# A change to a kernel

A Trainium2 kernel in raw Bass. Each change is traced through the code before it is run; then its result is given, and at the end why.

## The inputs

From the reference program:

~~~python
kernel_name = 'mk_metaformer_d1_conv_nchw768_r4_93a065'
~~~

The reference program's inputs, by name, type and shape:

~~~text
x: float32 [8, 192, 16, 16]
L0_conv_Wq: float32 [192, 192]
L0_conv_Wk: float32 [192, 192]
L0_conv_Wv: float32 [192, 192]
L0_conv_Wb: float32 [192, 12]
L0_conv_Wo: float32 [192, 192]
L0_ffn_gate_w: float32 [8, 192]
L0_ffn_gate_b: float32 [8]
L0_ffn_w_fc: float32 [8, 768, 192]
L0_ffn_b_fc: float32 [8, 768]
L0_ffn_w_proj: float32 [8, 192, 768]
L0_ffn_b_proj: float32 [8, 192]
~~~

## The kernel

This version passes the check below. Parts that the changes do not touch are left out, as marked.

~~~python
from contextlib import ExitStack
import concourse.bass as bass
from concourse import mybir
B, C, L = 8, 192, 256
TP = 128
NT = B * L // TP
H, D, CH = 12, 16, 16
NC = L // CH
HC = C // 2
KVW = 2 * H * D
QBW = H * D + H
E, HID = 8, 768
HB = HID // 128
ID0, MS0, MU0, MP0, BM0, TB0 = 0, 128, 160, 192, 194, 290
# ... lines 15 to 25 left out
DM0 = US0 + 1
HM0 = DM0 + ST
CW = HM0 + C // 3
# ... lines 29 to 42 stand in the diff
    ds = bass.ds
    ctx = ExitStack()
    with ctx:
        def sb(name, shape, dt=f32):
            return ctx.enter_context(nc.sbuf_tensor(name, shape, dt))
# ... lines 48 to 50 left out
        def sem(name):
            semaphores.append(held_by[0].enter_context(nc.semaphore(name)))
            return semaphores[-1]
        s_cst = sem("s_cst")
        def sem2(name):
            return [sem(f"{name}{u}") for u in range(2)]
        def dram(name, shape, dt=f32):
# ... lines 58 to 64 left out
        cst = sb("cst", [128, CW])
        ident = cst[:, ID0:ID0 + 128]
        x_sb = sb("x_sb", [128, NT, C])
        r_sb = sb("r_sb", [128, NT, C])
        st_sb = sb("st_sb", [128, NT, 6])
        mean = sb("mean", [128, NT])
# ... lines 71 to 79 stand in the diff
        ps = ctx.enter_context(nc.psum_tensor("ps", [128, 8, 512], f32))
        w_up = [sb(f"w_up{k}", [128, E, HID], f16) for k in range(5)]
        pjh = sb("pjh", [128, E, HB * C], f16)
# ... lines 83 to 103 left out
        def sbb(name, shape, dt=f32):
            return bridge.enter_context(nc.sbuf_tensor(name, shape, dt))
        DEEP = 2
        last_n = sbb("last_n", [128, CH, LH, CH])
        last_m = sbb("last_m", [128, CH, LH, CH])
        prod = sbb("prod", [128, LH * CH * CH // 4])
        spare = w_up[4][:, E - 3:E, :].rearrange("p e n -> p (e n)").bitcast(f32)
        nw = [spare[:, u * C:(u + 1) * C].rearrange("p (a r i) -> p a r i", a=3, r=4) for u in range(2)]
        ptw = [spare[:, 2 * (u + 1) * C:2 * (u + 2) * C].rearrange("p (a r i) -> p a r i", a=3, r=4) for u in range(2)]
        mtc = [sbb(f"mtc{v}", [128, H, CH]) for v in range(DEEP)]
        kvt = [sbb(f"kvt{v}", [128, H, 2 * D]) for v in range(DEEP)]
        qt = [sbb(f"qt{v}", [128, H, D]) for v in range(DEEP)]
        pt = [sbb(f"pt{v}", [128, H, 2 * CH]) for v in range(DEEP)]
        ld_m, ld_kv, ld_q, ld_p = ([ctx.enter_context(nc.semaphore(f"{n}{v}")) for v in range(DEEP)]
# ... lines 118 to 124 stand in the diff
                              d_n[8 * q:8 * q + 8, :, :].rearrange("t (c i) w -> (t c) i w", i=CH)
                              [:, :, g * LH * CH:(g + 1) * LH * CH]).then_inc(done, 16)
        lanes_in = [half[:, first:last, :].rearrange("p e n -> p (e n)")[:, 0:2 * LH * CH * CH].bitcast(f32)
                    .rearrange("p (i h j) -> p i h j", i=CH, h=LH)
                    for half, first, last in ((pjh, 0, 3), (pjl, E - 3, E))]
        inverses = [lanes_in[1], last_m]
        def load_inverse(eng, c):
            at = c % (NT // QT) * B
            for g in range(HS):
                eng.dma_start(mtc[c % DEEP][:, g * LH:(g + 1) * LH, :].rearrange("p h j -> p (h j)"),
                              inverses[c // (NT // QT)][LP * g + at:LP * g + at + B, :, :, :]
                              .rearrange("p i h j -> p i (h j)")).then_inc(ld_m[c % DEEP], 16)
        def load_kv(eng, c):
            eng.dma_start(kvt[c % DEEP][:, :, :].rearrange("p h d -> p (h d)"), d_kv[c, :, :]).then_inc(ld_kv[c % DEEP], 16)
        def load_q(eng, c):
# ... lines 140 to 157 stand in the diff
        s_bn = sem("s_bn")
        s_dv = sem("s_dv")
        s_eps = sem("s_eps")
        started = [0]
        def start_at_one(eng, end=None):
            end = len(semaphores) if end is None else end
            for s in semaphores[started[0]:end]:
                eng.sem_inc(s, ONE)
            started[0] = end
        def by_constant(eng, *values):
# ... lines 168 to 170 left out
            eng.wait_ge(s_cst, 16)
        def norm_statistics(chain, eps, lo, hi):
            me, mo = st_sb[:, lo:hi, 1], st_sb[:, lo:hi, 4]
            mn, ta, tb = mean[:, lo:hi], tmpa[:, lo:hi], tmpb[:, lo:hi]
            chain(nc.vector.tensor_tensor(mn, me, mo, ALU.add))
            chain(nc.vector.tensor_scalar(mn, mn, 0.5, None, ALU.mult))
            chain(nc.vector.tensor_tensor(ta, me, mn, ALU.subtract))
            chain(nc.vector.tensor_tensor(ta, ta, ta, ALU.mult))
# ... lines 179 to 197 stand in the diff
            tw = [sbm(f"tw{u}", [128, 2, C]) for u in range(2)]
            tTh = [sbm(f"tTh{u}", [HC, 2, 2, TP], f16) for u in range(2)]
            tTl = [sbm(f"tTl{u}", [HC, 2, 2, TP], f16) for u in range(2)]
            wqkvb_sb = sbm("wqkvb_sb", [HC, 2, KVW + QBW])
            wqh = sbm("wqh", [HC, 2, KVW + QBW], f16)
            wql = sbm("wql", [HC, 2, KVW + QBW], f16)
            kvw = [sbm(f"kvw{u}", [128, 2, H, 2 * D]) for u in range(3)]
            qw = [sbm(f"qw{u}", [128, 2, H, D]) for u in range(3)]
            qn = [sbm(f"qn{u}", [128, 2, H, 2 * D]) for u in range(2)]
            sqw = [sbm(f"sqw{u}", [128, 2, 2 * H, D]) for u in range(2)]
# ... lines 208 to 233 stand in the diff
                    for part, (lo, hi) in enumerate(PARTS):
                        sp.dma_start(x_sb[:, lo:hi, :], x.rearrange("p (t c) -> p t c", t=NT)[:, lo:hi, :])\
                            .then_inc(s_x[part], 16)
                        if part == 0:
                            sp.dma_start(wqkvb_sb[:, :, :], wqkvb.rearrange("p (a n) -> p a n", a=2)).then_inc(s_w, 16)
                            sp.dma_start(cst[:, :], consts).then_inc(s_cst, 16)
                    sp.dma_start(wo_sb[:, :, :], wo.rearrange("p (a n) -> p a n", a=2)).then_inc(s_wo, 16)
                    def store_kvq(b):
                        sp.wait_ge(kn_done, b + 1)
                        sp.dma_start(d_kv[2 * b:2 * b + 2, :, :].rearrange("t p c -> p t c"),
                                     kvw[b % 3][:, :, :, :].rearrange("p t h d -> p t (h d)")).then_inc(st_kv[b % 3], 16)
                        sp.wait_ge(q_in, b + 1)
# ... lines 246 to 278 left out
                def _(pool):
                    nc.gpsimd.memset(eps_c[:, :], -0.5).then_inc(s_eps, 1)
                    for u in range(2):
                        nc.gpsimd.memset(qn[u][:, :, :, :], 0.0).then_inc(pads, 1)
                    def unit_lanes(q):
                        lanes = (lane_m, last_m)[q]
                        nc.gpsimd.memset(lanes[:, :, :, :], 0.0).then_inc(pads, 1)
                        pool.wait_ge(pads, 2 + (CH + 1) * q + 1)
                        for j in range(CH):
                            nc.gpsimd.memset(lanes[:, j, :, j], 1.0).then_inc(pads, 1)
                    def residual(b):
# ... lines 290 to 319 stand in the diff
                    nc.scalar.activation(early_s[:, :], eps_c[0:1, 0:1], ACT.Silu)
                    act.wait_ge(s_w, 16)
                    nc.scalar.activation(wqh[:, :, :], wqkvb_sb[:, :, :], ACT.Copy, scale=WSCALE)
                    nc.scalar.activation(wqkvb_sb[:, :, :], wqkvb_sb[:, :, :], ACT.Copy, scale=WSCALE).then_inc(wq_high, 1)
                    def out_tT(b):
                        act.wait_ge(tT_filled, b + 1)
                        if b >= 2:
                            act.wait_ge(qb_done, 2 * b - 2)
                        nc.scalar.activation(tTh[b % 2][:, :, :, :].rearrange("p a b n -> p (a b n)"),
                                             ps[0:HC, 0, :], ACT.Copy).then_inc(tT_high, 1)
                    def out_kvq(b, j):
                        u = b % 3
                        act.wait_ge(kv_done, 2 * b + j + 1)
                        if j == 0 and b >= 3:
                            act.wait_ge(st_kv[u], 16 * (b // 3))
                            act.wait_ge(st_q[u], 16 * (b // 3))
                            act.wait_ge(kT_filled, 2 * b - 4)
                        nc.scalar.activation(kvw[u][:, j, :, :].rearrange("p h d -> p (h d)"),
                                             ps[:, 2, 0:KVW], ACT.Silu, scale=1.0 / WSCALE).then_inc(kv_out, 1)
# ... lines 339 to 351 stand in the diff
                    def out_kqT(b, j):
                        if b:
                            act.wait_ge(g_done[j], b)
                        act.wait_ge(kT_filled, 2 * b + j + 1)
                        nc.scalar.activation(kqT[j][:, :, 0, :], ps[:, 1, 0:3 * TP].rearrange("p (a n) -> p a n", a=3),
                                             ACT.Copy).then_inc(kT_out, 1)
# ... lines 358 to 391 stand in the diff
                    def chain(ins):
                        count[0] += 1
                        ins.then_inc(s_dv, 1)
                        dve.wait_ge(s_dv, count[0])
                    def moments(part):
                        lo, hi = PARTS[part]
                        dve.wait_ge(s_x[part], 16)
                        for t in range(lo, hi):
                            last = nc.vector.bn_stats(st_sb[:, t, :], x_sb[:, t, :])
                        last.then_inc(s_bn, 1)
                        dve.wait_ge(s_bn, part + 1)
# ... lines 403 to 414 stand in the diff
                        last.then_inc(t_ready, 1)
                    def low_t(b):
                        u = b % 2
                        dve.wait_ge(tT_high, b + 1)
                        if b >= 2:
                            dve.wait_ge(qb_done, 2 * b - 2)
                        nc.vector.tensor_tensor(tTl[u][:, :, :, :].rearrange("p a b n -> p (a b n)"), ps[0:HC, 0, :],
                                                tTh[u][:, :, :, :].rearrange("p a b n -> p (a b n)"), ALU.subtract)\
                            .then_inc(tT_out, 1)
# ... lines 424 to 437 stand in the diff
                        nc.vector.tensor_tensor(kvw[b % 3][:, :, :, 0:D], kvw[b % 3][:, :, :, 0:D],
                                                rnw[u][:, :, 0:H].unsqueeze(3).broadcast_to([128, 2, H, D]), ALU.mult)
                        if b >= 2:
                            dve.wait_ge(qT_filled, 2 * b - 2)
                            dve.wait_ge(q_in, b - 1)
# ... lines 443 to 503 stand in the diff
                    def token_transposes(b):
                        pe.wait_ge(t_ready, b + 1)
                        if b:
# ... lines 507 to 514 left out
                        last.then_inc(tT_filled, 1)
# ... lines 516 to 549 left out
                                                       qn[b % 2][:, j, 4 * a:4 * a + 4, :].rearrange("p h d -> p (h d)"), ident)
                        last.then_inc(qT_filled, 1)
                    def score(b, j):
# ... lines 553 to 565 stand in the diff
                    token_transposes(0)
                    token_transposes(1)
                    pe.wait_ge(wq_low, 1)
# ... lines 569 to 604 left out
        with ExitStack() as scan:
            def sbs(name, shape, dt=f32):
                return scan.enter_context(nc.sbuf_tensor(name, shape, dt))
            def of(name):
                return ctx.enter_context(nc.semaphore(name))
# ... lines 610 to 622 left out
            fcs = [x_sb[:, :, :].rearrange("p t c -> p (t c)"), sbs("fcs1", [128, 3 * HID])]
            pjs = [sbs(f"pjs{w}", [128, HB * C]) for w in range(2)]
            fs_first = of("fs_first")
            fs_ld = [of(f"fs_ld{w}") for w in range(2)]
# ... lines 627 to 634 stand in the diff
                of("oh_done"), of("ol_done"), of("y_done"), of("y_out"), of("bn_done"))
            state = ps[:, 0:4, 0:C]
            def expert_in(eng, e):
                w = e % 2
                landed = fs_first if e == 1 else fs_ld[w]
                if e >= 2:
                    eng.wait_ge(fs_hi, 4 * (e - 1))
                    eng.wait_ge(fs_lo, 3 * (e - 1))
                eng.dma_start(fcs[w][:, 0:HID], wfc[e, 0:128, :]).then_inc(landed, 16)
                eng.dma_start(fcs[w][0:64, HID:2 * HID], wfc[e, 128:C, :]).then_inc(landed, 16)
                eng.dma_start(fcs[w][64:128, HID:2 * HID], wfc[e, 0:64, :]).then_inc(landed, 16)
                eng.dma_start(fcs[w][:, 2 * HID:3 * HID], wfc[e, 64:C, :]).then_inc(landed, 16)
                eng.dma_start(pjs[w][:, :], wproj[e, :, :]).then_inc(landed, 16)
            with nc.Block() as block:
                @block.sync
                def _(sp):
# ... lines 651 to 655 left out
                    def kv_q_in(c):
# ... lines 657 to 659 left out
                        sp.wait_ge(qx_done, c - DEEP + 1)
# ... lines 661 to 664 left out
                    for c in range(NC - 2):
                        if c == 6:
                            sp.dma_start(gts[:, :, :], gate.rearrange("p (a n) -> p a n", a=2)).then_inc(s_gt, 16)
                            sp.dma_start(bq[:, :], bias).then_inc(s_gt, 16)
                        if c + 3 < NC:
                            kv_q_in(c + 3)
                        if c + 2 == NC - 2:
                            sp.wait_ge(end_p, 32)
                        sp.wait_ge(o_done, c + 1)
# ... lines 674 to 680 stand in the diff
                def _(pool):
                    def spread(dst, src, done):
                        for a in range(2):
# ... lines 684 to 686 left out
                        last.then_inc(done, 1)
                    nc.gpsimd.memset(zero[:, :], 0.0).then_inc(zu, 1)
                    for c in range(NC):
# ... lines 690 to 694 left out
                        if c == 0:
                            expert_in(pool, 0)
                            pool.wait_ge(wo_h, 1)
                            nc.gpsimd.tensor_tensor(wol[:, :, :], wo_sb[:, :, :], woh[:, :, :], ALU.subtract)\
                                .then_inc(wo_l, 1)
                            pool.wait_ge(last_ld, 16 * HS)
# ... lines 701 to 707 stand in the diff
                        ins.then_inc(g_prep, 1)
                        pool.wait_ge(g_prep, done[0])
                    pool.wait_ge(s_gt, 32)
                    chain(nc.gpsimd.tensor_copy(gth[:, :, :], gts[:, :, :]))
                    chain(nc.gpsimd.tensor_tensor(gtl[:, :, :], gts[:, :, :], gth[:, :, :], ALU.subtract))
# ... lines 713 to 721 left out
                        chain(nc.gpsimd.memset(xb[u][64:66, :], 1.0))
                @block.vector
                def _(dve):
# ... lines 725 to 740 stand in the diff
                            dve.wait_ge(end_n, 32)
                            dve.wait_ge(end_p, 32)
                        if i % 2 == 0:
                            dve.wait_ge(fs_hi, 4 * e + 2)
                            nc.vector.scalar_tensor_tensor(w_up[3][:, e, :], fcs[w][:, 0:HID], WSCALE, w_up[0][:, e, :],
                                                           ALU.mult, ALU.subtract).then_inc(fs_lo, 1)
                        else:
                            dve.wait_ge(fs_hi, 4 * e + 4)
                            nc.vector.scalar_tensor_tensor(w_up[4][0:64, e, :], fcs[w][0:64, HID:2 * HID], WSCALE,
                                                           w_up[1][0:64, e, :], ALU.mult, ALU.subtract).then_inc(fs_lo, 1)
                            nc.vector.scalar_tensor_tensor(pjl[:, e, :], pjs[w][:, :], WSCALE, pjh[:, e, :],
                                                           ALU.mult, ALU.subtract).then_inc(fs_lo, 1)
# ... lines 753 to 768 left out
                    for c in range(NC):
# ... lines 770 to 774 left out
                        nc.vector.tensor_tensor(uo[u][:, :], ub[u][:, :, :].rearrange("p h d -> p (h d)"), ps[:, 5, 0:C],
                                                ALU.subtract).then_inc(u_done, 1)
# ... lines 777 to 780 left out
                        if c + 1 < NC:
                            dve.wait_ge(ku_done, c + 1)
                            if c:
                                dve.wait_ge(o_done, c)
                            nc.vector.tensor_tensor(
# ... lines 786 to 791 stand in the diff
                            y_in(c - 1)
                    o_low(NC - 1)
# ... lines 794 to 799 left out
                    def chain(ins):
                        count[0] += 1
                        ins.then_inc(mv2, 1)
                        dve.wait_ge(mv2, count[0])
# ... lines 804 to 807 left out
                def _(act):
# ... lines 809 to 822 left out
                    def spread_q(c):
# ... lines 824 to 827 left out
                        for a in range(2):
                            last = nc.scalar.activation(qx[u][:, :, a, :].rearrange("p g (h d) -> p g h d", d=D),
                                                        qt[v][:, :, :].rearrange("p (g h) d -> p g h d", g=HG), ACT.Copy,
                                                        scale=cst[:, MP0 + a:MP0 + a + 1])
# ... lines 832 to 855 left out
                    def expert_high(i):
                        e, w = i // 2, i // 2 % 2
                        if i % 2 == 0:
# ... lines 859 to 862 left out
                            for k in range(2):
                                nc.scalar.activation(w_up[k][:, e, :], fcs[w][:, k * HID:(k + 1) * HID], ACT.Copy,
                                                     scale=WSCALE).then_inc(fs_hi, 1)
# ... lines 866 to 893 left out
                def _(pe):
                    def first(c):
# ... lines 896 to 901 left out
                    def w_and_u(c, u, n):
# ... lines 903 to 908 left out
                        for h in range(H):
                            for g in range(4):
                                rows = slice(32 * g, 32 * g + 32)
# ... lines 912 to 929 left out
                    def w_state(c, u, n):
# ... lines 931 to 934 left out
                        for g in range(HG):
                            for bb in range(4):
                                rows = slice(32 * bb, 32 * bb + 32)
# ... lines 938 to 940 left out
                    def k_u(c, u, n):
                        pe.wait_ge(u_done, c + 1)
                        pe.wait_ge(kx_done, c + 1)
                        for g in range(HG):
                            for bb in range(4):
                                rows = slice(32 * bb, 32 * bb + 32)
# ... lines 947 to 951 left out
                    def output(c, u, n):
# ... lines 953 to 956 left out
                        for g in range(HG):
                            for bb in range(4):
                                rows = slice(32 * bb, 32 * bb + 32)
# ... lines 960 to 963 left out
                        for h in range(H):
                            for w in range(4):
                                rows = slice(32 * w, 32 * w + 32)
# ... lines 967 to 1030 left out
        def sbr(name, shape, dt=f32):
            return route.enter_context(nc.sbuf_tensor(name, shape, dt))
# ... lines 1033 to 1054 left out
        before = sbr("before", [128, 2, E, E])
# ... lines 1056 to 1067 left out
        with nc.Block() as block:
# ... lines 1069 to 1090 left out
            def _(dve):
# ... lines 1092 to 1120 left out
                def chain(ins):
                    count[0] += 1
                    ins.then_inc(s_rt, 1)
                    dve.wait_ge(s_rt, ONE + count[0])
                def wide(ap):
                    return ap.unsqueeze(2).broadcast_to([128, NT, E])
                first = cst[:, TB0:TB0 + E].unsqueeze(1).broadcast_to([128, NT, E])
# ... lines 1128 to 1287 left out
        with nc.Block() as block:
            @block.tensor
            def _(pe):
                def transposes(s):
# ... lines 1292 to 1295 left out
                    for half in range(len(units(s))):
                        for k in range(3):
                            at = k * width(s) + half * TP
# ... lines 1299 to 1316 left out
                def down(s, e):
                    u = s % 2
                    ph, pl, bias = (t[:, ds(e, 1), :].rearrange("p e n -> p (e n)") for t in (pjh, pjl, bpw))
# ... lines 1320 to 1325 left out
                    for m in range(HB):
                        if m % 2 == 0:
                            pe.wait_ge(hl_done, ONE + NP * s + m // 2 + 1)
                        for k, (hs, ws) in enumerate(((hh, ph), (hl, ph), (hh, pl))):
                            for half in range(halves):
                                at = (m % 2) * width(s) + half * TP
# ... lines 1332 to 1358 left out
            def _(act):
# ... lines 1360 to 1365 left out
                for s in range(SL):
                    u = s % 2
                    for i in range(NP):
# ... lines 1369 to 1371 left out
                        nc.scalar.activation(hw[u][:, i, 0:2 * width(s)], ps[:, NP * u + i, 0:2 * width(s)], ACT.Gelu_apprx_tanh,
                                             scale=1.0 / WSCALE).then_inc(hw_done, 1)
# ... lines 1374 to 1479 left out
    tokens = a["x"].reshape(B, C, NC, CH).transpose(2, 0, 3, 1).reshape(NT, TP, C)
# ... lines 1481 to 1500 left out
~~~

## The check

Each version is built for the chip and then run in the instruction-level simulator with its race detector on. The run must end, and the outputs must be finite and agree with the reference within bounds. A version can fail by a data race, a semaphore race, a deadlock, NaN or inf, wrong values, a read of memory that it has not written, or a refusal by the build. The simulator fills memory that was never written with NaN and refuses most reads of bytes that still belong to an earlier tile.

## Change 1, to the kernel above

~~~diff
--- before.py
+++ after.py
@@ -29,14 +29,17 @@
 PT = 4
 QT, HS = 2, 2
 LP = 128 // HS
-INVERSE = {4: (0, 4), 5: (4, 7), 6: (7, 10), 7: (10, 15)}
-LATER = {0: (0, 3), 1: (3, 6), 2: (6, 8), 3: (8, 10), 4: (10, 15)}
+INVERSE = {5: (0, 5), 6: (5, 10), 7: (10, 15)}
+LATER = {0: (0, 3), 1: (3, 6), 2: (6, 9), 3: (9, 12), 4: (12, 15)}
+SHARE = 3
 LH = H // HS
 ONE = 1
 WSCALE = 64.0
 GSCALE = 1024.0
 SPILL = 2 * TP
 STATISTICS = 7
+SEED = 1597463007.0
+SEED2, SLOPE, TOP = 1595932665.0, -0.703952009, 1.68191391
 def program(nc, x, consts, wqkvb, wo, gate, wfc, bias, wproj, out):
     f32, f16 = mybir.dt.float32, mybir.dt.float16
     ALU, ACT, AX = mybir.AluOpType, mybir.ActivationFunctionType, mybir.AxisListType
@@ -71,9 +74,10 @@
         rstd = sb("rstd", [128, NT])
         tmpa = sb("tmpa", [128, NT])
         tmpb = sb("tmpb", [128, NT])
+        drop = sb("drop", [128, NT])
+        root = [[sb(f"root{u}{v}", [128, NT]) for v in range(2)] for u in range(2)]
         eps_c = sb("eps_c", [128, 1])
-        root = [[sb(f"root{u}{v}", [128, 4 * H if u else NT]) for v in range(2)] for u in range(2)]
-        beta = sb("beta", [128, NT, H])
+        bp = sb("bp", [128, NT, H, 2])
         wo_sb = sb("wo_sb", [HC, 2, C])
         woh = sb("woh", [HC, 2, C], f16)
         wol = sb("wol", [HC, 2, C], f16)
@@ -118,7 +122,7 @@
                                    for n in ("ld_m", "ld_kv", "ld_q", "ld_p"))
         end_n, end_p = (ctx.enter_context(nc.semaphore(n)) for n in ("end_n", "end_p"))
         last_ld = ctx.enter_context(nc.semaphore("last_ld"))
-        last_inv = ctx.enter_context(nc.semaphore("last_inv"))
+        last_inv = [ctx.enter_context(nc.semaphore(f"last_inv{u}")) for u in range(2)]
         def load_lanes(eng, lanes, q, done):
             for g in range(HS):
                 eng.dma_start(lanes[LP * g:LP * g + LP, :, :, :].rearrange("p i h j -> p i (h j)"),
@@ -140,18 +144,32 @@
             eng.dma_start(qt[c % DEEP][:, :, :].rearrange("p h d -> p (h d)"), d_q[c, :, :]).then_inc(ld_q[c % DEEP], 16)
         def load_p(eng, c):
             eng.dma_start(pt[c % DEEP][:, :, :].rearrange("p h i -> p (h i)"), d_pt[c, :, :]).then_inc(ld_p[c % DEEP], 16)
-        def eliminate(eng, math, lane_n, lane_m, m, done, first):
-            rows, w = CH - 1 - m, m + 1
-            pr = prod[:, 0:rows * LH * w].rearrange("p (i h j) -> p i h j", i=rows, h=LH)
-            below = lane_m[:, 0:w, :, m + 1:CH].rearrange("p j h i -> p i h j")
-            if first + 2 * m:
-                eng.wait_ge(done, first + 2 * m)
+        def eliminate(eng, math, lane_n, lane_m, m, done, heads):
+            lo, hi = heads
+            rows, w, n = CH - 1 - m, m + 1, hi - lo
+            at = lo * CH * CH // 4
+            pr = prod[:, at:at + rows * n * w].rearrange("p (i h j) -> p i h j", i=rows, h=n)
+            below = lane_m[:, 0:w, lo:hi, m + 1:CH].rearrange("p j h i -> p i h j")
+            if m:
+                eng.wait_ge(done, 2 * m)
             math.tensor_tensor(
-                pr, lane_n[:, m + 1:CH, :, m].unsqueeze(3).broadcast_to([128, rows, LH, w]),
-                lane_m[:, 0:w, :, m].rearrange("p j h -> p h j").unsqueeze(1).broadcast_to([128, rows, LH, w]),
+                pr, lane_n[:, m + 1:CH, lo:hi, m].unsqueeze(3).broadcast_to([128, rows, n, w]),
+                lane_m[:, 0:w, lo:hi, m].rearrange("p j h -> p h j").unsqueeze(1).broadcast_to([128, rows, n, w]),
                 ALU.mult).then_inc(done, 1)
-            eng.wait_ge(done, first + 2 * m + 1)
+            eng.wait_ge(done, 2 * m + 1)
             math.tensor_tensor(below, below, pr, ALU.subtract).then_inc(done, 1)
+        def inverse_root(chain, work, y, x):
+            i32 = mybir.dt.int32
+            n = x.shape[1]
+            a, b = work[0][:, 0:n], work[1][:, 0:n]
+            chain(nc.vector.tensor_scalar(a.bitcast(i32), x.bitcast(i32), -0.5, SEED, ALU.mult, ALU.add))
+            for k in range(3):
+                chain(nc.vector.tensor_tensor(b, a, a, ALU.mult))
+                chain(nc.vector.scalar_tensor_tensor(b, x, -0.5, b, ALU.mult, ALU.mult))
+                last = nc.vector.scalar_tensor_tensor(y if k == 2 else a, b, 1.5, a, ALU.add, ALU.mult)
+                if k < 2:
+                    chain(last)
+            return last
         held_by[0] = early
         PARTS = ((0, 4), (4, NT))
         s_x, s_w, s_wo = sem2("s_x"), sem("s_w"), sem("s_wo")
@@ -179,19 +197,6 @@
             chain(nc.vector.tensor_tensor(tb, st_sb[:, lo:hi, 2], st_sb[:, lo:hi, 5], ALU.add))
             chain(nc.vector.scalar_tensor_tensor(ta, tb, 1.0 / C, ta, ALU.mult, ALU.add))
             chain(nc.vector.tensor_scalar(ta, ta, eps, None, ALU.add))
-        def inverse_root(chain, work, y, x):
-            i32 = mybir.dt.int32
-            n = x.shape[1]
-            a, b = work[0][:, 0:n], work[1][:, 0:n]
-            chain(nc.vector.tensor_scalar(a.bitcast(i32), x.bitcast(i32), 1, None, ALU.logical_shift_right))
-            chain(nc.vector.tensor_scalar(a.bitcast(i32), a.bitcast(i32), -1, 0x5f3759df, ALU.mult, ALU.add))
-            for k in range(3):
-                chain(nc.vector.tensor_tensor(b, a, a, ALU.mult))
-                chain(nc.vector.scalar_tensor_tensor(b, x, -0.5, b, ALU.mult, ALU.mult))
-                last = nc.vector.scalar_tensor_tensor(y if k == 2 else a, b, 1.5, a, ALU.add, ALU.mult)
-                if k < 2:
-                    chain(last)
-            return last
         with ExitStack() as mix:
             def sbm(name, shape, dt=f32):
                 return mix.enter_context(nc.sbuf_tensor(name, shape, dt))
@@ -208,26 +213,29 @@
             ssw = [sbm(f"ssw{u}", [128, 2, 2 * H]) for u in range(2)]
             rnw = [sbm(f"rnw{u}", [128, 2, 2 * H]) for u in range(2)]
             kqT = [sbm(f"kqT{u}", [128, 3, 2, TP]) for u in range(2)]
-            part = [w_up[3][:, j, :].bitcast(f32).rearrange("p (s a r i) -> p s a r i", s=2, a=3, r=4) for j in range(2)]
+            part = [w_up[3][:, j, :].bitcast(f32).rearrange("p (h s i) -> p h s i", h=H, s=2) for j in range(2)]
+            near = [sbm(f"near{u}", [128, 4 * H]) for u in range(2)]
+            half = sbm("half", [128, 2])
+            btan = [sbm(f"btan{u}", [128, 2, H]) for u in range(3)]
             early_s = sbm("early_s", [1, 1])
             lane_n, lane_m = lanes_in
             t_ready, t_added, tT_filled, tT_high, tT_out = (sem("t_ready"), sem("t_added"), sem("tT_filled"),
                                                             sem("tT_high"), sem("tT_out"))
             wq_high, wq_low = sem("wq_high"), sem("wq_low")
             kv_done, qb_done, kv_out, qb_out = sem("kv_done"), sem("qb_done"), sem("kv_out"), sem("qb_out")
-            sq_done, sm_done, ss_done, rn_done, kn_done, q_in = (sem("sq_done"), sem("sm_done"), sem("ss_done"),
-                                                                 sem("rn_done"), sem("kn_done"), sem("q_in"))
+            sq_done, ss_done, rn_done, kn_done, q_in = (sem("sq_done"), sem("ss_done"), sem("rn_done"),
+                                                        sem("kn_done"), sem("q_in"))
             s_rs = sem("s_rs")
             kT_filled, qT_filled, kT_out, qT_out = (sem("kT_filled"), sem("qT_filled"), sem("kT_out"),
                                                     sem("qT_out"))
-            g_done, p_ready, part_out, nb_in, n_ready = (sem2("g_done"), sem("p_ready"), sem("part_out"), sem("nb_in"),
-                                                         sem2("n_ready"))
+            g_done, p_ready, part_in, n_ready = sem2("g_done"), sem("p_ready"), sem2("part_in"), sem2("n_ready")
+            s_nw, s_drop, bp_done, s_half = sem("s_nw"), sem("s_drop"), sem("bp_done"), sem("s_half")
             st_n, st_pt = sem2("st_n"), sem2("st_pt")
             st_kv, st_q = ([sem(f"{name}{u}") for u in range(3)] for name in ("st_kv", "st_q"))
             pads = sem("pads")
             s_inv = sem("s_inv")
             ln_ld = sem("ln_ld")
-            scores = ps[:, 4:8, 0:3 * 64].rearrange("p r (a s i) -> p a r s i", a=3, s=2)
+            scores = [ps[:, 4:8, j * 256:j * 256 + 3 * 64].rearrange("p r (a s i) -> p a r s i", a=3, s=2) for j in range(2)]
             with nc.Block() as block:
                 @block.sync
                 def _(sp):
@@ -290,30 +298,61 @@
                         pool.wait_ge(t_ready, b + 1)
                         nc.gpsimd.tensor_tensor(r_sb[:, 2 * b:2 * b + 2, :], x_sb[:, 2 * b:2 * b + 2, :],
                                                 tw[b % 2][:, :, :], ALU.add).then_inc(t_added, 1)
+                    steps = [0]
+                    def chain(ins):
+                        steps[0] += 1
+                        ins.then_inc(s_nw, 1)
+                        pool.wait_ge(s_nw, steps[0])
+                    def lengths(b):
+                        u, i32 = b % 2, mybir.dt.int32
+                        x, y = (w[u][:, :, :].rearrange("p t h -> p (t h)") for w in (ssw, rnw))
+                        a, r = near[0][:, :], near[1][:, :]
+                        pool.wait_ge(ss_done, b + 1)
+                        if b >= 2:
+                            pool.wait_ge(kn_done, b - 1)
+                        if b:
+                            pool.wait_ge(rn_done, b)
+                        chain(nc.gpsimd.tensor_scalar(x, x, 1e-6, None, ALU.add))
+                        chain(nc.gpsimd.tensor_scalar(a.bitcast(i32), x.bitcast(i32), -0.5, SEED2, ALU.mult, ALU.add))
+                        chain(nc.gpsimd.tensor_tensor(r, a, a, ALU.mult))
+                        chain(nc.gpsimd.tensor_tensor(r, r, x, ALU.mult))
+                        chain(nc.gpsimd.tensor_scalar(r, r, SLOPE, TOP, ALU.mult, ALU.add))
+                        chain(nc.gpsimd.tensor_tensor(a, a, r, ALU.mult))
+                        chain(nc.gpsimd.tensor_tensor(r, a, a, ALU.mult))
+                        chain(nc.gpsimd.tensor_tensor(r, r, x, ALU.mult))
+                        chain(nc.gpsimd.tensor_scalar(x, r, 0.375, -1.25, ALU.mult, ALU.add))
+                        chain(nc.gpsimd.tensor_tensor(r, r, x, ALU.mult))
+                        chain(nc.gpsimd.tensor_scalar(r, r, 1.875, None, ALU.add))
+                        nc.gpsimd.tensor_tensor(y, a, r, ALU.mult).then_inc(rn_done, 1)
+                    def betas(b):
+                        pool.wait_ge(qb_out, 2 * b + 2)
+                        for a in range(2):
+                            last = nc.gpsimd.tensor_scalar(bp[:, 2 * b:2 * b + 2, :, a], btan[b % 3][:, :, :], 1.0,
+                                                           half[:, a:a + 1], ALU.add, ALU.mult)
+                        last.then_inc(bp_done, 1)
                     def dense_q(b):
                         pool.wait_ge(kn_done, b + 1)
                         nc.gpsimd.tensor_copy(qw[b % 3][:, :, :, :], qn[b % 2][:, :, :, 0:D]).then_inc(q_in, 1)
-                    def inverse(b):
-                        lo, hi = INVERSE[b]
-                        if lo == 0:
-                            pool.wait_ge(pads, 2 + CH + 1)
-                            pool.wait_ge(ln_ld, 16 * HS)
-                        for m in range(lo, hi):
-                            eliminate(pool, nc.gpsimd, lane_n, lane_m, m, s_inv, 0)
                     residual(0)
                     residual(1)
                     unit_lanes(0)
+                    pool.wait_ge(s_cst, 16)
+                    nc.gpsimd.tensor_scalar(half[:, :], cst[:, MP0:MP0 + 2], 0.5, None, ALU.mult).then_inc(s_half, 1)
+                    pool.wait_ge(s_half, 1)
+                    betas(0)
+                    lengths(0)
                     residual(2)
                     unit_lanes(1)
                     dense_q(0)
                     residual(3)
                     for b in range(B):
+                        if b + 1 < B:
+                            betas(b + 1)
+                            lengths(b + 1)
                         if b + 4 < B:
                             residual(b + 4)
                         if b + 1 < B:
                             dense_q(b + 1)
-                        if b in INVERSE:
-                            inverse(b)
                 @block.scalar
                 def _(act):
                     act.wait_ge(s_eps, 1)
@@ -339,13 +378,15 @@
                         act.wait_ge(qb_done, 2 * b + j + 1)
                         nc.scalar.activation(qw[u][:, j, :, :].rearrange("p h d -> p (h d)"),
                                              ps[:, 3, 0:C], ACT.Silu, scale=1.0 / WSCALE)
-                        nc.scalar.activation(beta[:, 2 * b + j, :], ps[:, 3, C:QBW], ACT.Tanh, scale=0.5 / WSCALE)\
+                        if j == 0 and b >= 3:
+                            act.wait_ge(bp_done, b - 2)
+                        nc.scalar.activation(btan[u][:, j, :], ps[:, 3, C:QBW], ACT.Tanh, scale=0.5 / WSCALE)\
                             .then_inc(qb_out, 1)
                     def squares(b):
                         act.wait_ge(kv_out, 2 * b + 2)
                         act.wait_ge(qb_out, 2 * b + 2)
                         if b >= 2:
-                            act.wait_ge(sm_done, b - 1)
+                            act.wait_ge(ss_done, b - 1)
                         nc.scalar.activation(sqw[b % 2][:, :, 0:H, :], kvw[b % 3][:, :, :, 0:D], ACT.Square)
                         nc.scalar.activation(sqw[b % 2][:, :, H:2 * H, :], qw[b % 3][:, :, :, :], ACT.Square)\
                             .then_inc(sq_done, 1)
@@ -358,34 +399,37 @@
                         act.wait_ge(qT_filled, 2 * b + j + 1)
                         nc.scalar.activation(kqT[j][:, :, 1, :], ps[:, 0, 0:3 * TP].rearrange("p (a n) -> p a n", a=3),
                                              ACT.Copy).then_inc(qT_out, 1)
-                    def out_scores(b, j):
-                        act.wait_ge(p_ready, 2 * b + j + 1)
-                        if b:
-                            act.wait_ge(nb_in, 2 * b + j - 1)
-                        for a in range(2):
-                            last = nc.scalar.activation(part[j][:, a, :, :, :], scores[:, :, :, 0, a * CH:(a + 1) * CH],
-                                                        ACT.Copy, scale=cst[:, MP0 + a:MP0 + a + 1])
-                        last.then_inc(part_out, 1)
+                    def tokens(b):
+                        act.wait_ge(s_drop, 1 if b < PARTS[1][0] // 2 else 2)
+                        act.wait_ge(tT_filled, b - 1)
+                        act.wait_ge(t_added, b - 1)
+                        for t in range(2 * b, 2 * b + 2):
+                            last = nc.scalar.activation(tw[b % 2][:, t % 2, :], x_sb[:, t, :], ACT.Identity,
+                                                        bias=drop[:, t:t + 1], scale=rstd[:, t:t + 1])
+                        last.then_inc(t_ready, 1)
                     out_tT(0)
                     out_tT(1)
-                    for b in range(2):
-                        for j in range(2):
-                            out_kvq(b, j)
-                        squares(b)
+                    for j in range(2):
+                        out_kvq(0, j)
+                    squares(0)
+                    tokens(2)
+                    for j in range(2):
+                        out_kvq(1, j)
+                    squares(1)
                     out_tT(2)
-                    act.wait_ge(s_cst, 16)
+                    tokens(3)
                     for b in range(B):
                         out_kqT(b, 0)
                         if b + 2 < B:
                             out_kvq(b + 2, 0)
                         out_kqT(b, 1)
-                        out_scores(b, 0)
                         if b + 3 < B:
                             out_tT(b + 3)
+                        if b + 4 < B:
+                            tokens(b + 4)
                         if b + 2 < B:
                             out_kvq(b + 2, 1)
                             squares(b + 2)
-                        out_scores(b, 1)
                 @block.vector
                 def _(dve):
                     count = [0]
@@ -403,12 +447,11 @@
                         norm_statistics(chain, 1e-6, lo, hi)
                     def deviation(part):
                         lo, hi = PARTS[part]
-                        inverse_root(chain, root[0], rstd[:, lo:hi], tmpa[:, lo:hi]).then_inc(s_rs, 1)
+                        inverse_root(chain, root[part], rstd[:, lo:hi], tmpa[:, lo:hi]).then_inc(s_rs, 1)
                         dve.wait_ge(s_rs, part + 1)
+                        nc.vector.scalar_tensor_tensor(drop[:, lo:hi], mean[:, lo:hi], -1.0, rstd[:, lo:hi], ALU.mult, ALU.mult)\
+                            .then_inc(s_drop, 1)
                     def tokens(b):
-                        if b >= 2:
-                            dve.wait_ge(tT_filled, b - 1)
-                            dve.wait_ge(t_added, b - 1)
                         for t in range(2 * b, 2 * b + 2):
                             last = nc.vector.tensor_scalar(tw[b % 2][:, t % 2, :], x_sb[:, t, :],
                                                            mean[:, t:t + 1], rstd[:, t:t + 1], ALU.subtract, ALU.mult)
@@ -424,14 +467,9 @@
                     def sums(b):
                         u = b % 2
                         dve.wait_ge(sq_done, b + 1)
-                        nc.vector.tensor_reduce(ssw[u][:, :, :], sqw[u][:, :, :, :], AX.X, ALU.add).then_inc(sm_done, 1)
-                        nc.vector.tensor_scalar(beta[:, 2 * b:2 * b + 2, :], beta[:, 2 * b:2 * b + 2, :], 0.5, 0.5,
-                                                ALU.mult, ALU.add)
-                        dve.wait_ge(sm_done, b + 1)
-                        nc.vector.tensor_scalar(ssw[u][:, :, :], ssw[u][:, :, :], 1e-6, None, ALU.add).then_inc(ss_done, 1)
-                        dve.wait_ge(ss_done, b + 1)
-                        inverse_root(chain, root[1], rnw[u][:, :, :].rearrange("p t h -> p (t h)"),
-                                     ssw[u][:, :, :].rearrange("p t h -> p (t h)")).then_inc(rn_done, 1)
+                        if b >= 2:
+                            dve.wait_ge(rn_done, b - 1)
+                        nc.vector.tensor_reduce(ssw[u][:, :, :], sqw[u][:, :, :, :], AX.X, ALU.add).then_inc(ss_done, 1)
                     def norm(b):
                         u = b % 2
                         dve.wait_ge(rn_done, b + 1)
@@ -443,61 +481,62 @@
                         nc.vector.tensor_tensor(qn[u][:, :, :, 0:D], qw[b % 3][:, :, :, :],
                                                 rnw[u][:, :, H:2 * H].unsqueeze(3).broadcast_to([128, 2, H, D]), ALU.mult)\
                             .then_inc(kn_done, 1)
-                    def masked_q(b, j):
+                    def masked(b, j):
+                        i = 2 * b + j
                         dve.wait_ge(g_done[j], b + 1)
                         if b:
                             dve.wait_ge(st_pt[j], 16 * b)
+                            dve.wait_ge(n_ready[j], b)
                         nc.vector.tensor_tensor(
-                            ptw[j][:, :, :, :], scores[:, :, :, 1, :],
+                            ptw[j][:, :, :, :], scores[j][:, :, :, 1, :],
                             cst[:, MU0:MU0 + 32].unsqueeze(1).unsqueeze(1).broadcast_to([128, 3, 4, 32]), ALU.mult)\
                             .then_inc(p_ready, 1)
-                    def scaled_k(b, j):
-                        i = 2 * b + j
-                        dve.wait_ge(part_out, i + 1)
+                        dve.wait_ge(bp_done, b + 1)
+                        nc.vector.tensor_tensor(
+                            part[j][:, :, :, :].rearrange("p (a r) s i -> p a r s i", a=3),
+                            scores[j][:, :, :, 0, :].rearrange("p a r (s i) -> p a r s i", s=2),
+                            bp[:, i, :, :].rearrange("p (a r) s -> p a r s", a=3).unsqueeze(4)
+                            .broadcast_to([128, 3, 4, 2, CH]), ALU.mult).then_inc(part_in[j], 1)
                         if b:
                             dve.wait_ge(st_n[j], 16 * b)
-                        nc.vector.tensor_tensor(nw[j][:, :, :, :], part[j][:, 0, :, :, :], part[j][:, 1, :, :, :], ALU.add)\
-                            .then_inc(nb_in, 1)
-                        dve.wait_ge(nb_in, i + 1)
-                        dve.wait_ge(ss_done, b + 1)
-                        nc.vector.tensor_tensor(
-                            nw[j][:, :, :, :].rearrange("p a r i -> p (a r) i"),
-                            nw[j][:, :, :, :].rearrange("p a r i -> p (a r) i"),
-                            beta[:, i, :].unsqueeze(2).broadcast_to([128, H, CH]), ALU.mult).then_inc(n_ready[j], 1)
+                        dve.wait_ge(part_in[j], b + 1)
+                        nc.vector.tensor_tensor(nw[j][:, :, :, :].rearrange("p a r i -> p (a r) i"), part[j][:, :, 0, :],
+                                                part[j][:, :, 1, :], ALU.add).then_inc(n_ready[j], 1)
+                    def inverse(b):
+                        lo, hi = INVERSE[b]
+                        if lo == 0:
+                            dve.wait_ge(pads, 2 + CH + 1)
+                            dve.wait_ge(ln_ld, 16 * HS)
+                        for m in range(lo, hi):
+                            eliminate(dve, nc.vector, lane_n, lane_m, m, s_inv, (0, LH))
                     moments(0)
-                    dve.wait_ge(wq_high, 1)
-                    nc.vector.tensor_tensor(wql[:, :, :], wqkvb_sb[:, :, :], wqh[:, :, :], ALU.subtract).then_inc(wq_low, 1)
                     deviation(0)
                     tokens(0)
                     tokens(1)
+                    dve.wait_ge(wq_high, 1)
+                    nc.vector.tensor_tensor(wql[:, :, :], wqkvb_sb[:, :, :], wqh[:, :, :], ALU.subtract).then_inc(wq_low, 1)
                     low_t(0)
                     low_t(1)
                     moments(1)
+                    deviation(1)
                     sums(0)
-                    deviation(1)
-                    tokens(2)
                     dve.wait_ge(pads, 2)
+                    low_t(2)
                     norm(0)
-                    low_t(2)
-                    tokens(3)
                     dve.wait_ge(s_cst, 16)
                     for b in range(B):
                         if b:
-                            masked_q(b - 1, 1)
+                            masked(b - 1, 1)
                         if b + 1 < B:
                             sums(b + 1)
-                        if b:
-                            scaled_k(b - 1, 1)
-                        masked_q(b, 0)
-                        if b + 4 < B:
-                            tokens(b + 4)
+                        masked(b, 0)
+                        if b + 3 < B:
+                            low_t(b + 3)
                         if b + 1 < B:
                             norm(b + 1)
-                        if b + 3 < B:
-                            low_t(b + 3)
-                        scaled_k(b, 0)
-                    masked_q(B - 1, 1)
-                    scaled_k(B - 1, 1)
+                        if b in INVERSE:
+                            inverse(b)
+                    masked(B - 1, 1)
                 @block.tensor
                 def _(pe):
                     pe.wait_ge(s_cst, 16)
@@ -553,13 +592,14 @@
                         i = 2 * b + j
                         pe.wait_ge(kT_out, i + 1)
                         pe.wait_ge(qT_out, i + 1)
-                        if i:
-                            pe.wait_ge(part_out, i)
+                        if b:
+                            pe.wait_ge(p_ready, i - 1)
+                            pe.wait_ge(part_in[j], b)
                         for a in range(3):
                             for g in range(4):
                                 for q in range(4):
                                     rows, cols = slice(32 * q, 32 * q + D), slice(32 * g, 32 * g + 32)
-                                    last = nc.tensor.matmul(ps[cols, 4 + q, 64 * a:64 * a + 64],
+                                    last = nc.tensor.matmul(ps[cols, 4 + q, 256 * j + 64 * a:256 * j + 64 * a + 64],
                                                             kqT[j][rows, a, 0, cols], kqT[j][rows, a, :, cols],
                                                             start=True, stop=True)
                         last.then_inc(g_done[j], 1)
@@ -627,8 +667,8 @@
             mv2, sq2 = of("mv2"), of("sq2")
             fs_hi, fs_lo, zu, wo_h, wo_l, s_gt, g_prep = (
                 of("fs_hi"), of("fs_lo"), of("zu"), of("wo_h"), of("wo_l"), of("s_gt"), of("g_prep"))
-            m_beta, mb_done, wy_done, wx_done, ub_done, kx_done, qx_done, w_t, w_out, q_t, q_out = (
-                of("m_beta"), of("mb_done"), of("wy_done"), of("wx_done"), of("ub_done"), of("kx_done"), of("qx_done"),
+            mb_done, wy_done, wx_done, ub_done, kx_done, qx_done, w_t, w_out, q_t, q_out = (
+                of("mb_done"), of("wy_done"), of("wx_done"), of("ub_done"), of("kx_done"), of("qx_done"),
                 of("w_t"), of("w_out"), of("q_t"), of("q_out"))
             ws_done, u_done, ku_done, s_ready, o_done, ow_done, o_t, oh_done, ol_done, y_done, y_out, bn_done = (
                 of("ws_done"), of("u_done"), of("ku_done"), of("s_ready"), of("o_done"), of("ow_done"), of("o_t"),
@@ -674,7 +714,8 @@
                         load_p(sp, c + 2)
                         if c + 4 < NC:
                             if c + 4 == NT // 2:
-                                sp.wait_ge(last_inv, 2 * (CH - 1))
+                                for u in range(2):
+                                    sp.wait_ge(last_inv[u], 2 * (CH - 1))
                             inverse_in(c + 4)
                     start_at_one(sp)
                 @block.gpsimd
@@ -701,7 +742,7 @@
                         elif c % 2 == 1 and c >= 5:
                             expert_in(pool, (c - 1) // 2)
                         for m in range(*LATER.get(c, (0, 0))):
-                            eliminate(pool, nc.gpsimd, last_n, last_m, m, last_inv, 0)
+                            eliminate(pool, nc.gpsimd, last_n, last_m, m, last_inv[0], (0, SHARE))
                     done = [0]
                     def chain(ins):
                         done[0] += 1
@@ -725,16 +766,11 @@
                     def spread_m(c):
                         u, v = c % 2, c % DEEP
                         dve.wait_ge(ld_m[v], 16 * HS * (c // DEEP + 1))
-                        nc.vector.tensor_tensor(mtc[v][:, :, :], mtc[v][:, :, :],
-                                                beta[:, c, :].unsqueeze(2).broadcast_to([128, H, CH]), ALU.mult)\
-                            .then_inc(m_beta, 1)
-                        dve.wait_ge(m_beta, c + 1)
                         if c >= 2:
                             dve.wait_ge(wy_done, c - 1)
                         nc.vector.tensor_tensor(
                             mb[u][:, :, :, :], mtc[v][:, :, :].unsqueeze(2).broadcast_to([128, H, 2, CH]),
-                            cst[:, MP0:MP0 + 2].unsqueeze(1).unsqueeze(3).broadcast_to([128, H, 2, CH]), ALU.mult)\
-                            .then_inc(mb_done, 1)
+                            bp[:, c, :, :].unsqueeze(3).broadcast_to([128, H, 2, CH]), ALU.mult).then_inc(mb_done, 1)
                     def expert_low(i):
                         e, w = i // 2, i // 2 % 2
                         if i == 0:
@@ -786,6 +822,11 @@
                                 s_sb[1 - u][:, :, :, :], state.rearrange("p b (g n) -> p b g n", n=GW),
                                 cst[:, HM0:HM0 + GW].unsqueeze(1).unsqueeze(1).broadcast_to([128, 4, HG, GW]), ALU.mult)\
                                 .then_inc(s_ready, 1)
+                        if c in LATER:
+                            if c == 0:
+                                dve.wait_ge(last_ld, 16 * HS)
+                            for m in range(*LATER[c]):
+                                eliminate(dve, nc.vector, last_n, last_m, m, last_inv[1], (SHARE, LH))
                         if c >= 2:
                             expert_low(c - 2)
                         if c:
~~~

### Trace

1. The hunks, in the diff's order.
 - INVERSE and LATER get new ranges; SHARE, SEED, SEED2, SLOPE and TOP are added.
 - `drop`, `root` and `bp` [128,NT,H,2] replace `root`/`beta`.
 - `last_inv` becomes a pair.
 - `eliminate` takes a head range and a `prod` offset; `inverse_root` moves and uses a float seed.
 - Mix scope: `part` is re-laid, `near`, `half` and `btan` are added, semaphores are swapped, and `scores` becomes two views of PSUM banks 4 to 7.
 - Pool gains `lengths` and `betas` and loses `inverse`.
 - ACT gains `tokens` and loses `out_scores`; `btan` replaces `beta`.
 - DVE gets a shorter `sums`, `masked` and `inverse`, in a new order.
 - PE `score` writes at column 256*j and has new waits.
 - Scan: sp waits on both `last_inv`; Pool and DVE share the elimination; `spread_m` uses `bp`.

2. Elimination split. Is `prod` shared between Pool and DVE? Pool has heads (0,3), so at = 0; DVE has (3,6), so at = 3*256//4 = 192. rows*w = (15-m)(m+1) peaks at 64 for m = 7, so Pool takes 0..191 and DVE 192..383. `prod` holds 6*64 = 384, so they are disjoint. The lanes split on the h axis. Each side counts its own `last_inv[u]` to 30, and sp at c = 4 waits for both. LATER covers 0..14 over c = 0..4, and DVE waits `last_ld` at c = 0. In the mix scope only DVE eliminates, with INVERSE covering 0..14 at b = 5, 6, 7. `eliminate` there still waits 2m and 2m+1 on `s_inv`. This closes.

3. Arithmetic of the roots. `-0.5` times the integer image plus 1597463007 (0x5f3759df) is the old seed computed in fp32. Its loss is tens of units in 2^23, and three Newton steps on DVE absorb it. On Pool, y = a(1.875 - 1.25r + 0.375r²) with r = x·a² is a third-order step after a tuned first step. The scratch write into x (`ssw`) comes after x is last needed as input. The values look sound.

4. `ssw`, `rnw`, `near`. Does `sums(2)` overwrite `ssw[0]` while Pool uses it? It waits `rn_done` >= 1, the last increment of lengths(0). `rnw[0]` at b = 2 waits `kn_done` >= 1, after norm(0). `near` at b = 1 waits `rn_done` >= 1. `sqw` reuse waits `ss_done` b-1, which the reduce increments. Each closes on its printed wait.

5. `bp` and `btan`. betas(0) waits `qb_out` >= 2, when both Tanh writes of b = 0 are done; `half` is guarded by `s_half` >= 1. At b = 3, ACT waits `bp_done` >= 1 before rewriting `btan[0]`. DVE waits `bp_done` b+1 in `masked`; betas(7) is reached at Pool trip 6. Scan reads lie past the block. This closes.

6. ACT `tokens` and start order. tokens(2) waits `s_drop` >= 2 (both parts), `tT_filled` >= 1 and `t_added` >= 1. `drop` follows `s_rs`, so rstd is written. Pool residual(2) sits after lengths(0), which needs sums(0), which needs squares(0), which ACT issues before tokens(2): no cycle. DVE low_t(2) now precedes norm(0) and needs out_tT(2), after squares(1). That needs the projections of b = 1 and token_transposes(2) on PE ahead of any wait on `kn_done`; the PE main sequence is left out. The old ACT order also placed out_tT(2) before out_kqT(0,0), which suits this. No cycle can be shown.

7. `part`, `nw`, `ptw`. `part[j]` is rewritten after `n_ready[j]` >= b, `nw[j]` after `st_n[j]` >= 16b, `ptw[j]` after `st_pt[j]` >= 16b. The add waits `part_in[j]` >= b+1. Layout: `bp` is [h, s] and `part` is [h, s, i] with h = a*4+r, matching the score view. This closes.

8. Score bytes. `scores[j]` is `ps[:, 4:8, j*256 : j*256+192]`. For score(1,0), i = 2: `p_ready` >= 1 and `part_in[0]` >= 1 cover both DVE reads of the first use. For score(0,1), i = 1, there is no wait beyond `kT_out` >= 2 and `qT_out` >= 2, and its bytes are columns 256 to 447, fresh. So no byte is overwritten early.

9. Score banks. Do the two halves sit in different banks? One bank holds 512 fp32 per partition, so columns 0..191 and 256..447 of `ps[:, 4+q]` are the same bank, for all of banks 4 to 7. Both cover all quadrants: `cols` runs 0..127, and DVE reads 128 partitions. The Trainium skill's PSUM page says a TensorE write and a VectorE read of one bank and quadrant collide even at disjoint columns, giving an error and wrong data, with no arbitration.

10. Is score(0,1) ordered against masked(0,0)? DVE reads banks 4 to 7 after `g_done[0]` >= 1. PE goes on to score(0,1), whose own waits are `kT_out` and `qT_out` >= 2. ACT supplies those in out_kqT(0,1), after out_kqT(0,0) and out_kvq(2,0). Their printed waits name `g_done`, `kT_filled`, `qT_filled` and projection counts; none names `p_ready` or `part_in`. Nothing printed makes score(0,1) wait for masked(0,0).

11. A middle trip: score(3,0), i = 6, waits `p_ready` >= 5 and `part_in[0]` >= 3. These cover masked(2,0), the fifth, but not masked(2,1), the sixth, which reads columns 256..447 of the same banks. The last score(7,1) waits `p_ready` >= 14 and `part_in[1]` >= 7, so masked(7,0), the fifteenth, may still be reading. Every trip leaves such a pair open.

12. The removed code is telling: the old `score` waited `part_out` >= i, so every reader of the banks had finished. The old `out_scores` waited `p_ready` before ACT read banks that DVE had only read, an order that byte dependencies do not ask for. The change keeps byte order and drops bank order.

13. Weighing: elimination, roots, betas and tokens close. The start order on PE is not fully visible. The clear fault is PE writing banks 4 to 7 while DVE reads their other half, unordered from the first block pair on. The forecast is a PSUM bank conflict, reported as a data race.

Verdict before the run: it fails with a data race (chance of passing: 17 in 100).

### Result

The version failed with a data race.

~~~text
PsumBankConflict: PSUM bank conflict (core 0): DVE READ(ps) and the earlier PE WRITE(ps) both use PSUM bank 4, partitions 0-31, and nothing orders them: the earlier instruction is PE instruction #149 and engine DVE is only synchronized with PE instructions through #132.
Prior Instruction I-1319 :  PE Matmult wait:S[qT_out]>=2 out=[dt.float32@ps_set+2304:[[4096, 32], [1, 64]]] in=[dt.float32@kqT1_set:[[768, 16], [128, 2], [1, 32]], dt.float32@kqT1_set:[[768, 16], [1, 32]]] start_tensor_calc=True stop_tensor_calc=True tile_size=(32, 32) tile_position=(0, 0) 
Current Instruction I-874 : DVE TensorTensor wait:S[g_done0]>=1 out=[dt.float32@w_up4_set+2304:[[3072, 128], [1, 384]]] in=[dt.float32@ps_set+2080:[[4096, 128], [64, 3], [512, 4], [1, 32]], dt.float32@cst_set+160:[[754, 128], [0, 3], [0, 4], [1, 32]]] op=AluOpType.mult  update:S[p_ready]++1
~~~

## Trying a fix

Steps 9 and 10 found this: PE #149, `qT_out` >= 2, writes score(0,1) into bank 4; I-874, waiting `g_done0` >= 1, is masked(0,0)'s first read. DVE knows PE through #132. Each `score` must wait for both reads of the preceding score, step 11's pairs included.

~~~diff
--- before.py
+++ after.py
@@ -593,7 +593,7 @@
                         pe.wait_ge(kT_out, i + 1)
                         pe.wait_ge(qT_out, i + 1)
-                        if b:
-                            pe.wait_ge(p_ready, i - 1)
-                            pe.wait_ge(part_in[j], b)
+                        if i:
+                            pe.wait_ge(p_ready, i)
+                            pe.wait_ge(part_in[1 - j], b + j)
                         for a in range(3):
                             for g in range(4):
~~~

For j = 1 the waits cover masked(b,0); for j = 0 they cover masked(b-1,1), so one score at a time holds banks 4 to 7. Older reads follow through PE's previous wait. DVE reaches each masked read behind the same sums, norm and low_t calls that stood before its old PSUM read. The risks are the left-out PE order, which low_t ahead of norm could deadlock, and a later hidden fault in seeds or scan. Chance of passing: 77 in 100.

The patched version passed the check.

The run confirms that the two waits order the accesses the check tests, and that no deadlock or second fault follows; the patched version was not run on a chip. It cures the fault rather than quieting it. `p_ready` >= i adds nothing, since DVE counts `part_in[1 - j]` later. Given up is the overlap of one score's matmuls with the reads of the preceding score, so the column split at `256 * j` now buys nothing.

## Why change 1 failed

The rule is the Trainium skill's PSUM page: two engines must be ordered per bank and quadrant, not per address. Before the change, `part_out` >= i under `if i:` supplied that order, since ACT counted it only after `p_ready` and its own reads.

A chip would be harmed when the accesses overlap: that page measured an error and mostly wrong reads even on disjoint columns.

The trace in hindsight. The forecast was right. Step 9 decided it, by putting both column ranges in one bank, and step 10 named the very pair in the message.

The recount of step 11 holds: `score(3, 0)` waits for `p_ready` >= 5, and `masked(2, 1)` is the sixth; `score(7, 1)` waits for 14, and `masked(7, 0)` is the fifteenth.

Step 6 on the start order, and steps 10 and 11 on what else PE does before a score, rested on left-out PE lines. The failing run settles step 10. It stopped before the later pairs of step 11. The patched version keeps the elimination, roots, betas and token order of steps 2 to 7, so those doubts close in the simulator. No second fault was named.

To carry over. When a PSUM buffer is doubled by column offset, check whether both halves fall in one 2 KiB bank and quadrant. If they do, every access by one engine, read or write, still has to be ordered against the other engine's accesses to either half.
